# A change to a kernel

A Trainium2 kernel in Tile for eight cores. Each change is traced through the code before it is run; then its result is given, and at the end why.

## The inputs

From the reference program:

~~~python
kernel_name = 'mk_seq_postln_d1_jaxref_r8_66d5f3'
~~~

The reference program's inputs, by name, type and shape, before any split over the cores:

~~~text
L0_attn_x: bfloat16 [2, 2048, 128]
L0_attn_ln_gamma: bfloat16 [128]
L0_attn_ln_beta: bfloat16 [128]
L0_attn_in_proj_w: bfloat16 [512, 128]
L0_attn_conv_w: bfloat16 [256, 1, 4]
L0_attn_conv_b: bfloat16 [256]
L0_attn_x_proj_w: bfloat16 [96, 256]
L0_attn_dt_proj_w: bfloat16 [256, 64]
L0_attn_dt_proj_b: bfloat16 [256]
L0_attn_A_log: bfloat16 [256, 16]
L0_attn_D: bfloat16 [256]
L0_attn_out_proj_w: bfloat16 [128, 256]
L0_ffn_Wg: bfloat16 [128, 8]
L0_ffn_bg: bfloat16 [8]
L0_ffn_W1: bfloat16 [8, 128, 512]
L0_ffn_b1: bfloat16 [8, 512]
L0_ffn_W2: bfloat16 [8, 512, 128]
L0_ffn_b2: bfloat16 [8, 128]
~~~

## The kernel

This version passes the check below.

~~~python
import numpy as np
import ml_dtypes
import concourse.bass as bass
import concourse.tile as tile
from concourse import mybir
F32 = mybir.dt.float32
BF = mybir.dt.bfloat16
HF = mybir.dt.float16
ACTF = mybir.ActivationFunctionType
ALU = mybir.AluOpType
ALL8 = [list(range(8))]
def input_shard_spec():
    return {"L0_attn_x": ("core_a", None, None)}
def _tables():
    un = np.zeros((128, 4, 2, 128))
    red = np.zeros((128, 4, 2, 128))
    for b in range(2):
        for c in range(4):
            for h in range(2):
                for a in range(16):
                    for nh in range(2):
                        src = b * 64 + c * 16 + a
                        dst = nh * 64 + b * 32 + h * 16 + a
                        un[src, c, h, dst] = 1
                        red[dst, c, h, src] = 1
    first = np.zeros((128, 512))
    first[:, 0:128] = np.eye(128)
    first[:, 128:256] = 2 * np.eye(128)
    first[:, 256:320] = np.vstack([np.eye(64), np.eye(64)])
    first[:, 384:512] = np.eye(128, k=-1)
    first[0, 384:511] -= 1
    bf = ml_dtypes.bfloat16
    return first.astype(bf), un.reshape(128, 1024).astype(bf), red.reshape(128, 1024).astype(bf)
def kernel(tc, ins, outs):
    nc = tc.nc
    I = {k.replace("L0_attn_", "").replace("L0_ffn_", "f_"): v for k, v in ins.items()}
    I = {k: v[tuple(slice(None) for _ in v.shape)] for k, v in I.items()}
    out = outs[0][:, :, :]
    first_np, un_np, red_np = _tables()
    t_first = nc.inline_tensor(first_np, name="t_first")
    t_un = nc.inline_tensor(un_np, name="t_un")
    t_red = nc.inline_tensor(red_np, name="t_red")
    t_mask = nc.inline_tensor(np.array([[0.0], [1.0], [1.0], [1.0]], np.float32), name="t_mask")
    pid = nc.sync.partition_id()
    c = pid % 4
    from contextlib import ExitStack
    with ExitStack() as st:
        W = st.enter_context(tc.tile_pool(name="w", bufs=1))
        S = st.enter_context(tc.tile_pool(name="s", bufs=1))
        R = st.enter_context(tc.tile_pool(name="r", bufs=2))
        D = st.enter_context(tc.tile_pool(name="dr", bufs=1, space=bass.MemoryType.DRAM))
        PA = st.enter_context(tc.tile_pool(name="pa", bufs=2, space=bass.MemoryType.PSUM))
        PB = st.enter_context(tc.tile_pool(name="pb", bufs=2, space=bass.MemoryType.PSUM))
        PC = st.enter_context(tc.tile_pool(name="pc", bufs=1, space=bass.MemoryType.PSUM))
        PD = st.enter_context(tc.tile_pool(name="pd", bufs=2, space=bass.MemoryType.PSUM))
        PE_ = st.enter_context(tc.tile_pool(name="pe", bufs=1, space=bass.MemoryType.PSUM))
        xt = S.tile([128, 4, 128], BF, name="xt")
        xh = S.tile([12, 128], BF, name="xh")
        tab = W.tile([128, 512], BF, name="tab")
        w1p = W.tile([128, 8, 512], HF, name="w1p")
        pre = W.tile([128, 2], F32, name="pre")
        eps6 = W.tile([128, 1], F32, name="eps6")
        identb, id2, redA, shift = tab[:, 0:128], tab[:, 128:256], tab[:, 256:384], tab[:, 384:512]
        win = W.tile([128, 2, 2, 128], BF, name="win")
        cw = W.tile([128, 2, 4], BF, name="cw")
        vec = W.tile([128, 8], BF, name="vec")
        xpw = W.tile([96, 256], BF, name="xpw")
        dtw = W.tile([128, 2, 64], BF, name="dtw")
        opw = W.tile([128, 256], BF, name="opw")
        alog = W.tile([128, 8], BF, name="alog")
        unw = W.tile([128, 8, 128], BF, name="unw")
        redw = W.tile([128, 8, 128], BF, name="redw")
        maskt = W.tile([128, 1], F32, name="maskt")
        w1 = W.tile([128, 8, 512], BF, name="w1")
        w2 = W.tile([128, 8, 4, 128], BF, name="w2")
        b2 = W.tile([128, 8, 128], BF, name="b2")
        wg = W.tile([128, 8], BF, name="wg")
        wgf = W.tile([128, 8], F32, name="wgf")
        warm = W.tile([128, 512], BF, name="warm")
        identh = W.tile([128, 128], HF, name="identh")
        identf = W.tile([128, 128], F32, name="identf")
        xperm = W.tile([96, 96], BF, name="xperm")
        vecf = W.tile([128, 8], F32, name="vecf")
        ones_b = W.tile([128, 128], BF, name="ones_b")
        nhalf = W.tile([128, 8], F32, name="nhalf")
        dg = W.tile([128, 8, 128], BF, name="dg")
        wz = W.tile([128, 2, 128], HF, name="wz")
        xpt = W.tile([128, 2, 96], BF, name="xpt")
        dtt = W.tile([64, 2, 128], BF, name="dtt")
        owt = W.tile([128, 2, 128], BF, name="owt")
        A = W.tile([128, 8], F32, name="A")
        st6 = S.tile([128, 5, 6], F32, name="st6")
        mv = S.tile([128, 5, 2], F32, name="mv")
        rstd = S.tile([128, 5], F32, name="rstd")
        hT = S.tile([128, 4, 131], HF, name="hT")
        uc = S.tile([128, 2, 4, 128], HF, name="uc")
        sz = S.tile([128, 2, 4, 128], BF, name="sz")
        xd = S.tile([96, 512], HF, name="xd")
        dd = S.tile([128, 4, 2, 2, 128], BF, name="dd")
        uD = S.tile([128, 2, 4, 128], BF, name="uD")
        NA = 3
        ab = [S.tile([128, 8, 514], F32, name=f"ab{i}") for i in range(NA)]
        dbb = [S.tile([128, 8, 514], BF, name=f"dbb{i}") for i in range(2)]
        hsb = [S.tile([128, 8, 514], BF, name=f"hsb{i}") for i in range(2)]
        bcb = [S.tile([128, 2, 8, 512], HF, name=f"bcb{i}") for i in range(2)]
        zt = ab[2][:, 0:2, 2:514]
        xn = bcb[1][:, 0, 0:2, :].rearrange("p j t -> p (j t)")[:, 0:640].rearrange("p (k t) -> p k t", k=5)
        wconv = bcb[1][:, 1, 0:2, :].rearrange("p h (k d) -> p h k d", k=4)
        rc = [S.tile([128, 2, 2, 128], BF, name=f"rc{k}") for k in range(4)]
        bcd = [D.tile([32, 8, 128], HF, name=f"bcd{k}") for k in range(4)]
        yr = [S.tile([128, 256], BF, name=f"yr{k}") for k in range(4)]
        ev = [D.tile([8, 128, 128], BF, name=f"ev{k}") for k in range(4)]
        x1e = S.tile([128, 4, 129], F32, name="x1e")
        x1 = x1e[:, :, 0:128]
        x1T = S.tile([128, 4, 128], HF, name="x1T")
        acc = S.tile([128, 4, 128], F32, name="acc")
        wgt = S.tile([128, 4, 8], F32, name="wgt")
        fo = S.tile([128, 4, 128], BF, name="fo")
        shared = [t[:] for t in rc + bcd + yr + ev]
        EN = mybir.EngineType
        with tc.collective(replica_groups=ALL8, shared_outs=shared, sems=16) as cc, tc.manual_schedule(
            engines={EN.Pool, EN.DVE, EN.Activation, EN.PE, EN.SP}
        ):
            sm = cc.sems
            x = I["x"]
            ap = bass.AP
            nc.scalar.dma_start(out=cw[:], in_=I["conv_w"].rearrange("(h p) o k -> p h (o k)", p=128))
            nc.scalar.dma_start(out=tab[:], in_=t_first[:, :])
            nc.scalar.dma_start(out=win[:].rearrange("p q h m -> p (q h) m"), in_=I["in_proj_w"].rearrange("(g p) m -> p g m", p=128))
            v0 = x[0, bass.ds(c * 128, 128), :]
            nc.sync.dma_start(
                out=xt[:], in_=ap(v0.tensor, v0.offset, [[128, 128], [512 * 128, 4], [1, 128]], runtime_checks=v0.runtime_checks)
            )
            vh = x[0, bass.ds(c * 128 + 509, 3), :]
            nc.sync.dma_start(
                out=xh[3:12, :], in_=ap(vh.tensor, vh.offset, [[512 * 128, 3], [128, 3], [1, 128]], runtime_checks=vh.runtime_checks)
            )
            nc.sync.dma_start(out=xh[0:3, :], in_=x[0, bass.ds((c * 128 + 2045) % 2048, 3), :])
            nc.scalar.dma_start(out=xpw[:], in_=I["x_proj_w"][:, :])
            nc.scalar.dma_start(out=dtw[:], in_=I["dt_proj_w"].rearrange("(h p) m -> p h m", p=128))
            for i, nm in enumerate(["ln_gamma", "ln_beta"]):
                nc.gpsimd.dma_start(out=vec[:, i : i + 1], in_=I[nm].unsqueeze(1))
            for i, nm in enumerate(["conv_b", "dt_proj_b", "D"]):
                nc.gpsimd.dma_start(out=vec[:, 2 + 2 * i : 4 + 2 * i], in_=I[nm].rearrange("(h p) -> p h", p=128))
            nc.sync.dma_start(out=maskt[:], in_=t_mask[bass.ds(c, 1), :].to_broadcast([128, 1]))
            w2v = I["f_W2"].rearrange("e (q h) d -> h e q d", h=128)
            nc.sync.dma_start(out=unw[:].rearrange("p a b -> p (a b)"), in_=t_un[:, :])
            nc.sync.dma_start(out=w1[:], in_=I["f_W1"].rearrange("e d h -> d e h"))
            nc.sync.dma_start(out=w2[:, 0:4], in_=w2v[:, 0:4])
            for nh in range(2):
                for b in range(2):
                    va = I["A_log"][bass.ds(pid * 16, 16), nh * 8 : nh * 8 + 8]
                    nc.sync.dma_start(
                        out=alog[nh * 64 + b * 32 : nh * 64 + b * 32 + 32, :],
                        in_=ap(va.tensor, va.offset, [[128 * 16, 2], [16, 16], [1, 8]], runtime_checks=va.runtime_checks),
                    )
            nc.scalar.dma_start(out=opw[:], in_=I["out_proj_w"][:, :])
            nc.vector.memset(warm[:], 0.0)
            scr = [PD.tile([128, 512], F32, name="pd")[:]]
            def keep(n):
                for _ in range(n):
                    nc.tensor.matmul(scr[0], warm[:, 0:128], warm[:, 0 : scr[0].shape[-1]], start=scr[0].shape[-1] == 512, stop=scr[0].shape[-1] == 512, skip_group_check=True)
            keep(10)
            nc.gpsimd.memset(nhalf[:], -0.5)
            nc.gpsimd.memset(eps6[:], 1e-6)
            nc.scalar.activation(pre[:, 0:1], warm[:, 0:1], ACTF.Sqrt)
            nc.gpsimd.tensor_copy(vecf[:], vec[:])
            for t in ab:
                nc.gpsimd.memset(t[:, :, 0:2], 0.0)
            for t in dbb:
                nc.gpsimd.memset(t[:, :, 0:2], 0.0)
            nc.gpsimd.memset(ones_b[:], 1.0)
            nc.gpsimd.memset(x1e[:, :, 128:129], 1.0)
            nc.gpsimd.memset(b2[:], 0.0)
            nc.gpsimd.dma_start(out=w1p[127:128], in_=I["f_b1"].unsqueeze(0))
            nc.gpsimd.dma_start(out=wgf[127:128], in_=I["f_bg"].unsqueeze(0))
            nc.vector.tensor_copy(identh[:], identb)
            nc.vector.tensor_copy(identf[:], identb)
            nc.vector.tensor_copy(xperm[:, 0:64], identb[0:96, 0:64])
            nc.vector.tensor_copy(
                xperm[:, 64:96].rearrange("p (n q j) -> p n q j", n=2, q=2),
                identb[0:96, 64:96].rearrange("p (q n j) -> p n q j", n=2, q=2),
            )
            nc.vector.memset(mv[:, 4, :], 1.0)
            nc.vector.tensor_tensor(
                out=dg[:],
                in0=identb.unsqueeze(1).to_broadcast([128, 8, 128]),
                in1=cw[:].rearrange("p h k -> p (h k)").unsqueeze(2).to_broadcast([128, 8, 128]),
                op=ALU.mult,
            )
            for h in range(2):
                ps = PA.tile([128, 4, 128], F32, name="ps")
                nc.tensor.matmul(ps[:], win[:, 0, h, :], dg[:, 4 * h : 4 * h + 4, :], start=True, stop=True)
                if h == 0:
                    nc.scalar.copy(wconv[:, h], ps[:])
            pw_ = PC.tile([128, 4, 128], F32, name="py")
            for h in range(2):
                nc.tensor.matmul(pw_[:, h, :], win[:, 1, h, :], identb, start=True, stop=True)
            for k in range(4):
                nc.vector.bn_stats(st6[:, k, :], xt[:, k, :])
            nc.vector.bn_stats(st6[0:12, 4, :], xh[:])
            for k in range(4):
                nc.vector.bn_aggr(mv[:, k, :], st6[:, k, :])
            nc.vector.bn_aggr(mv[0:12, 4, :], st6[0:12, 4, :])
            nc.scalar.activation(rstd[:], mv[:, :, 1], ACTF.Sqrt, bias=eps6[:, 0:1])
            nc.scalar.copy(wconv[:, 1], ps[:])
            nc.vector.tensor_copy(wz[:], pw_[:, 0:2, :])
            nc.vector.reciprocal(rstd[:], rstd[:])
            pe1 = PE_.tile([128, 4, 128], F32, name="pe")
            for h in range(2):
                nc.tensor.matmul(pe1[:, h, 0:96], xpw[:, h * 128 : h * 128 + 128], xperm[0:96, 0:96], start=True, stop=True)
                nc.tensor.matmul(pe1[0:64, 2 + h, :], dtw[:, h, :], identb, start=True, stop=True)
            for h in range(2):
                nc.tensor.matmul(pw_[:, 2 + h, :], opw[:, h * 128 : h * 128 + 128], identb, start=True, stop=True)
            nc.scalar.copy(xpt[:], pe1[:, 0:2, 0:96])
            nc.scalar.copy(dtt[:], pe1[0:64, 2:4, :])
            nc.scalar.activation(pre[:, 1:2], warm[:, 0:1], ACTF.Silu)
            keep(4)
            for k in range(4):
                nc.vector.tensor_scalar(xn[:, k, :], xt[:, k, :], mv[:, k, 0:1], rstd[:, k : k + 1], ALU.subtract, ALU.mult)
            nc.vector.tensor_scalar(xn[0:12, 4, :], xh[:], mv[0:12, 4, 0:1], rstd[0:12, 4:5], ALU.subtract, ALU.mult)
            nc.vector.tensor_scalar_mul(owt[:], pw_[:, 2:4, :], 0.5)
            ps = PD.tile([128, 4, 128], F32, name="pd")
            for k in range(4):
                nc.tensor.matmul(ps[:, k, :], xn[:, k, :], identh[:], start=True, stop=True)
            ps2 = PE_.tile([128, 512], F32, name="pe")
            nc.tensor.matmul(ps2[:, 0:12], xn[0:12, 4, :], identh[0:12, 0:12], start=True, stop=True)
            keep(4)
            nc.vector.tensor_scalar(hT[:, 0:2, 3:131], ps[:, 0:2], vecf[:, 0:1], vecf[:, 1:2], ALU.mult, ALU.add)
            nc.scalar.activation(hT[:, 2:4, 3:131], ps[:, 2:4], ACTF.Identity, bias=vecf[:, 1:2], scale=vecf[:, 0:1])
            nc.vector.tensor_scalar(
                hT[:, :, 0:3], ps2[:, 0:12].rearrange("p (k t) -> p k t", k=4), vecf[:, 0:1], vecf[:, 1:2], ALU.mult, ALU.add
            )
            nc.vector.tensor_scalar_mul(hT[:, 0, 0:3], hT[:, 0, 0:3], maskt[:, 0:1])
            pz = [PC.tile([128, 512], F32, name="py"), PE_.tile([128, 512], F32, name="pe")]
            px = PD.tile([128, 512], F32, name="pd")
            n0 = n1 = 0
            def send_bc(k):
                return cc.remote_dma_broadcast_einops(
                    bcd[k][:], xd[64:96, k * 128 : k * 128 + 128], remote_sem=sm[k], repeat="R n t -> S n R t"
                )
            def send_rc(k):
                return cc.remote_dma_broadcast_einops(
                    rc[k][:].rearrange("p a b d -> p (a b d)"),
                    dd[:, k].rearrange("p a b d -> p (a b d)"),
                    remote_sem=sm[4 + k],
                    rearrange="R (S a) f -> S (R a) f",
                    sizes={"a": 16},
                )
            for h in range(2):
                nc.tensor.matmul(pz[h][:], wz[:, h, :], hT[:, :, 3:131], start=True, stop=True)
                nc.scalar.activation(zt[:, h], pz[h][:], ACTF.Tanh, scale=0.5)
                nc.vector.scalar_tensor_tensor(
                    sz[:, h].rearrange("p k t -> p (k t)"), zt[:, h], 1.0, pz[h][:], ALU.add, ALU.mult
                )
            pcv = [PA.tile([128, 4, 128], F32, name="ps") for _ in range(2)]
            for i in range(2):
                for h in range(2):
                    for kk in range(4):
                        nc.tensor.matmul(
                            pcv[i][:, 2 * h : 2 * h + 2],
                            wconv[:, h, kk, :],
                            hT[:, 2 * i : 2 * i + 2, kk : kk + 128],
                            start=(kk == 0),
                            stop=(kk == 3),
                        )
            for i in range(2):
                for h in range(2):
                    nc.scalar.activation(uc[:, h, 2 * i : 2 * i + 2], pcv[i][:, 2 * h : 2 * h + 2], ACTF.Silu, bias=vecf[:, 2 + h : 3 + h])
                for h in range(2):
                    nc.tensor.matmul(px[0:96, i * 256 : i * 256 + 256], xpt[:, h, :], uc[:, h, 2 * i : 2 * i + 2], start=(h == 0), stop=(h == 1))
                if i == 0:
                    nc.vector.tensor_copy(xd[64:96, 0:128], px[64:96, 0:128])
                    n0 = send_bc(0)
                nc.vector.tensor_copy(xd[0:64, i * 256 : i * 256 + 256], px[0:64, i * 256 : i * 256 + 256])
            nc.vector.tensor_copy(xd[64:96, 128:512], px[64:96, 128:512])
            for i in range(2):
                ps = PA.tile([128, 4, 128], F32, name="ps")
                for h in range(2):
                    nc.tensor.matmul(ps[:, 2 * h : 2 * h + 2], dtt[:, h, :], xd[0:64, i * 256 : i * 256 + 256], start=True, stop=True)
                for h in range(2):
                    nc.scalar.activation(dd[:, 2 * i : 2 * i + 2, 0, h, :], ps[:, 2 * h : 2 * h + 2], ACTF.Softplus, bias=vecf[:, 4 + h : 5 + h])
                nc.vector.tensor_tensor(
                    out=dd[:, 2 * i : 2 * i + 2, 1, :, :],
                    in0=dd[:, 2 * i : 2 * i + 2, 0, :, :],
                    in1=uc[:, :, 2 * i : 2 * i + 2, :].rearrange("p h k t -> p k h t"),
                    op=ALU.mult,
                )
                for k in (2 * i, 2 * i + 1):
                    n1 = send_rc(k)
                if i == 0:
                    for k in range(1, 4):
                        send_bc(k)
            for k in range(4):
                cc.wait_inc(sm[k], n0, acquire=[bcd[k][:]])
                cc.wait_inc(sm[4 + k], n1, acquire=[rc[k][:]])
            for h in range(2):
                nc.vector.tensor_scalar_mul(uD[:, h], uc[:, h], vecf[:, 6 + h : 7 + h])
            nc.vector.tensor_tensor(out=uD[:], in0=uD[:], in1=sz[:], op=ALU.mult)
            scr[0] = PD.tile([128, 512], F32, name="pd")[:]
            keep(7)
            nc.scalar.activation(A[:], alog[:], ACTF.Exp)
            nc.vector.tensor_scalar_mul(A[:], A[:], -1.0)
            def load_moe():
                nc.sync.dma_start(out=b2[0:1], in_=I["f_b2"].unsqueeze(0))
                nc.sync.dma_start(out=wg[:], in_=I["f_Wg"][:, :])
            def shift_w1(e):
                p = PA.tile([128, 512], F32, name="ps")
                nc.tensor.matmul(p[:], shift, w1[:, e, :], start=True, stop=True)
                nc.scalar.copy(w1p[0:127, e, :], p[0:127])
            def load_bc(k, q, lo=0, hi=8):
                bc = bcb[k % 2]
                for nh in range(2):
                    for b in range(2):
                        p0 = nh * 64 + b * 32
                        src = bcd[k][q * 8 + nh * 16 + lo : q * 8 + nh * 16 + hi, 4 * b : 4 * b + 4, :]
                        src = src.rearrange("n c t -> n (c t)").unsqueeze(0).to_broadcast([32, hi - lo, 512])
                        nc.sync.dma_start(out=bc[p0 : p0 + 32, q, lo:hi], in_=src)
            pdl = {}
            dut = {}
            pdu = {}
            def unperm_u(k):
                pdu[k] = PA.tile([128, 512], F32, name="ps")
                unperm_(k, 1, pdu[k])
                dut[k] = R.tile([128, 512], BF, name="du", bufs=4)
                nc.scalar.copy(dut[k][:], pdu[k][:])
            def unperm_d(k):
                pdl[k] = PB.tile([128, 512], F32, name="pb")
                unperm_(k, 0, pdl[k])
            def unperm_(k, q, pp):
                for c4 in range(4):
                    for h in range(2):
                        nc.tensor.matmul(
                            pp[:, c4 * 128 : c4 * 128 + 128], unw[:, c4 * 2 + h, :], rc[k][:, q, h, :], start=(h == 0), stop=(h == 1)
                        )
            def exp_(n):
                k, j = divmod(n, 8)
                nc.scalar.activation(ab[k % NA][:, j, 2:514], pdl[k][:], ACTF.Exp, scale=A[:, j : j + 1])
            def db(p, eng):
                k, q = divmod(p, 4)
                eng.tensor_tensor(
                    out=dbb[k % 2][:, 2 * q : 2 * q + 2, 2:514],
                    in0=dut[k][:].unsqueeze(1).to_broadcast([128, 2, 512]),
                    in1=bcb[k % 2][:, 0, 2 * q : 2 * q + 2],
                    op=ALU.mult,
                )
            def db1(j):
                nc.vector.tensor_tensor(out=dbb[0][:, j, 2:514], in0=dut[0][:], in1=bcb[0][:, 0, j], op=ALU.mult)
            def col(p):
                k, q = divmod(p, 4)
                if k:
                    nc.vector.tensor_copy(dbb[k % 2][:, 2 * q : 2 * q + 2, 1:2], hsb[(k - 1) % 2][:, 2 * q : 2 * q + 2, 513:514])
            def scan(n):
                k, j = divmod(n, 8)
                nc.vector.tensor_tensor_scan(hsb[k % 2][:, j], ab[k % NA][:, j], dbb[k % 2][:, j], 0.0, ALU.mult, ALU.add)
            def hc2(n):
                k, j = divmod(n, 8)
                nc.vector.tensor_tensor(
                    out=dbb[k % 2][:, j : j + 2, 2:514], in0=hsb[k % 2][:, j : j + 2, 2:514], in1=bcb[k % 2][:, 1, j : j + 2], op=ALU.mult
                )
            def hcs(ms):
                ms = list(ms)
                while ms:
                    if len(ms) > 1 and ms[1] == ms[0] + 1:
                        hc2(ms[0])
                        ms = ms[2:]
                    else:
                        hc(ms.pop(0), nc.vector)
            def hc(n, eng):
                k, j = divmod(n, 8)
                eng.tensor_tensor(out=dbb[k % 2][:, j, 2:514], in0=hsb[k % 2][:, j, 2:514], in1=bcb[k % 2][:, 1, j], op=ALU.mult)
            py = {}
            cnt = {}
            def red(n):
                k, j = divmod(n, 8)
                i = cnt.get(k, 0)
                cnt[k] = i + 1
                if n >= 29:
                    for h in range(2):
                        for c4 in range(4):
                            nc.tensor.matmul(
                                py[k][:, h * 128 : h * 128 + 128],
                                redw[:, c4 * 2 + h, :],
                                dbb[k % 2][:, j, 2 + c4 * 128 : 2 + c4 * 128 + 128],
                                start=False,
                                stop=(n == 31 and c4 == 3 and h == 1),
                                skip_group_check=True,
                            )
                    if n == 31:
                        ycopy(k, py[k])
                    return
                last = 7 if k < 3 else 4
                if i == 0:
                    py[k] = PC.tile([128, 512], F32, name="py")
                p = py[k]
                nc.tensor.matmul(p[:], redA, dbb[k % 2][:, j, 2:514], start=(i == 0), stop=(i == last))
                if i == last:
                    ya = R.tile([128, 512], BF, name="ya")
                    nc.scalar.copy(ya[:], p[:])
                    py[k] = ya
            def ycopy(k, p):
                ys = R.tile([128, 256], BF, name="ys")
                nc.scalar.copy(ys[:], p[:, 0:256])
                py[k] = ys
            def red2(k):
                p = PA.tile([128, 512], F32, name="ps") if k < 3 else PC.tile([128, 512], F32, name="py")
                for h in range(2):
                    for c4 in range(4):
                        nc.tensor.matmul(
                            p[:, h * 128 : h * 128 + 128],
                            redw[:, c4 * 2 + h, :],
                            py[k][:, c4 * 128 : c4 * 128 + 128],
                            start=(c4 == 0 and h == 0),
                            stop=(k < 3 and c4 == 3 and h == 1),
                            skip_group_check=True,
                        )
                if k == 3:
                    py[k] = p
                    return
                ycopy(k, p)
            def ysend(k):
                n = cc.remote_dma_broadcast_einops(yr[k][:], py[k][:], remote_sem=sm[8 + k], rearrange="R (S a) f -> S (R a) f", sizes={"a": 16})
                cc.wait_inc(sm[8 + k], n, acquire=[yr[k][:]])
            s3 = {}
            def s3a(k):
                yg = R.tile([128, 2, 128], BF, name="yg")
                nc.vector.tensor_tensor(out=yg[:], in0=yr[k][:].rearrange("p (h t) -> p h t", h=2), in1=sz[:, :, k, :], op=ALU.mult)
                s3[k] = (s3[k], yg)
            def s3a_pre(k):
                po = PE_.tile([128, 512], F32, name="pe")
                po = po[:, 0:128]
                nc.tensor.matmul(po, id2, xt[:, k, :], start=True, stop=False)
                for h in range(2):
                    nc.tensor.matmul(po, uD[:, h, k, :], owt[:, h, :], start=False, stop=False)
                s3[k] = po
            def s3a_pe(k):
                po, yg = s3[k]
                for h in range(2):
                    nc.tensor.matmul(po, yg[:, h, :], owt[:, h, :], start=False, stop=(h == 1))
                s3[k] = po
            def ln_stats(src):
                s6 = R.tile([128, 6], F32, name="s6")
                m2 = R.tile([128, 2], F32, name="m2")
                nc.vector.bn_stats(s6[:], src)
                nc.vector.bn_aggr(m2[:], s6[:])
                rs = R.tile([128, 1], F32, name="rs")
                nc.vector.tensor_scalar_add(rs[:], m2[:, 1:2], 1e-5)
                nc.gpsimd.tensor_tensor(out=rs[:], in0=rs[:], in1=nhalf[:, 0:1], op=ALU.pow)
                return m2, rs
            def s3b(k):
                s3[k] = (s3[k],) + ln_stats(s3[k])
            def s3c(k):
                po, m2, rs = s3[k]
                nc.vector.tensor_scalar(x1[:, k, :], po, m2[:, 0:1], rs[:, 0:1], ALU.subtract, ALU.mult)
            def s3c_pe(k):
                pt = PE_.tile([128, 512], F32, name="pe")[:, 0:128]
                nc.tensor.transpose(pt, x1e[:, k, 1:129], identf[:])
                x1Tf = R.tile([128, 128], F32, name="x1Tf")
                nc.scalar.copy(x1T[:, k, :], pt)
                nc.scalar.copy(x1Tf[:], pt)
                s3[k] = x1Tf
            def s3c_lg(k):
                x1Tf = s3[k]
                pg = PE_.tile([128, 512], F32, name="pe")
                nc.tensor.matmul(pg[:, 0:8], x1Tf[:], wgf[:], start=True, stop=True)
                s3[k] = pg
            def s3d(k):
                pg = s3[k]
                m8 = R.tile([128, 8], F32, name="m8")
                nc.vector.max(m8[:], pg[:, 0:8])
                nm = R.tile([128, 1], F32, name="nm")
                nc.vector.tensor_scalar_mul(nm[:], m8[:, 0:1], -0.5)
                s3[k] = (pg, m8, nm)
            def s3d_a(k):
                pg, m8, nm = s3[k]
                th = R.tile([128, 8], F32, name="th")
                nc.scalar.activation(th[:], pg[:, 0:8], ACTF.Tanh, bias=nm[:, 0:1], scale=0.5)
                lg = R.tile([128, 8], F32, name="lg")
                nc.scalar.copy(lg[:], pg[:, 0:8])
                pg = lg
                s3[k] = (pg, m8, th)
            def s3e(k):
                pg, m8, th = s3[k]
                dn = R.tile([128, 8], F32, name="dn")
                V = nc.vector
                ops = [
                    lambda: V.tensor_scalar(dn[:], th[:], -1.0, 1.0, ALU.mult, ALU.add),
                    lambda: V.reciprocal(dn[:], dn[:]),
                    lambda: V.scalar_tensor_tensor(ex[:], th[:], 1.0, dn[:], ALU.add, ALU.mult, accum_out=su[:]),
                    lambda: V.reciprocal(su[:], su[:]),
                    lambda: V.scalar_tensor_tensor(ex[:], pg[:, 0:8], m8[:, 1:2], ex[:], ALU.is_ge, ALU.mult),
                    lambda: V.tensor_scalar_mul(wgt[:, k, :], ex[:], su[:, 0:1]),
                ]
                ex = R.tile([128, 8], F32, name="ex")
                su = R.tile([128, 1], F32, name="su")
                drips.extend(ops)
            drips = []
            def drip():
                if drips:
                    drips.pop(0)()
            gts = {}
            pos = {}
            def moe1(k, e):
                moe1_pe(k, e)
                gelu(k, e)
            phs = {}
            def moe1_pe(k, e):
                ph = PA.tile([128, 4, 128], F32, name="ps")
                for q in range(4):
                    nc.tensor.matmul(ph[:, q, :], w1p[:, e, q * 128 : q * 128 + 128], x1T[:, k, :], start=True, stop=True)
                phs[k, e] = ph
            def gelu(k, e):
                ph = phs.pop((k, e))
                g = R.tile([128, 4, 128], BF, name="g", bufs=6)
                nc.scalar.activation(g[:], ph[:], ACTF.Gelu)
                gts[k, e] = g
            banks = []
            accp = []
            scaled = {}
            used = [0]
            owner = {}
            def moe2(k, e):
                if not banks:
                    banks.extend([PD.tile([128, 512], F32, name="pd"), PD.tile([128, 512], F32, name="pd"), PB.tile([128, 512], F32, name="pb")])
                i = used[0] % len(banks)
                if owner.get(i) in pos:
                    moe_dve(*owner[i])
                owner[i] = (k, e)
                po = banks[i][:, 0:128]
                used[0] += 1
                nc.tensor.matmul(po, ones_b[:], b2[:, e, :], start=True, stop=False)
                for q in range(4):
                    nc.tensor.matmul(po, gts[k, e][:, q, :], w2[:, e, q, :], start=False, stop=(q == 3))
                pos[k, e] = po
            def moe_pe(k, e):
                if e < 8:
                    moe1(k, e)
                if e >= 1:
                    moe2(k, e - 1)
            def moe_dve(k, e):
                if (k, e) not in pos:
                    return
                if on_act(k, e):
                    sc = R.tile([128, 128], HF, name="sc", bufs=4)
                    nc.scalar.activation(sc[:], pos.pop((k, e)), ACTF.Identity, scale=wgt[:, k, e : e + 1])
                    scaled[k, e] = sc
                    return
                src = x1[:, k, :] if e == 0 or (k, e) == (1, 6) else acc[:, k, :]
                nc.vector.scalar_tensor_tensor(
                    acc[:, k, :], pos.pop((k, e)), wgt[:, k, e : e + 1], src, ALU.mult, ALU.add
                )
            def on_act(k, e):
                return k == 0 or (k == 1 and e < 6)
            def moe_acc(k, e):
                o = accp[0][:, k * 128 : k * 128 + 128]
                nc.tensor.matmul(o, identh[:], scaled[k, e][:], start=(e == 0), stop=(k == 1 and e == 5), skip_group_check=True)
                if k == 0 and e == 7:
                    nc.tensor.matmul(o, identf[:], x1[:, k, :], start=False, stop=True, skip_group_check=True)
            def facc(k):
                return accp[0][:, k * 128 : k * 128 + 128] if k < 1 else acc[:, k, :]
            def fin_a(k):
                V = nc.vector
                s6 = R.tile([128, 6], F32, name="s6")
                m2 = R.tile([128, 2], F32, name="m2")
                rs = R.tile([128, 1], F32, name="rs")
                def last():
                    V.tensor_scalar_add(rs[:], m2[:, 1:2], 1e-5)
                    nc.gpsimd.tensor_tensor(out=rs[:], in0=rs[:], in1=nhalf[:, 0:1], op=ALU.pow)
                ops = [lambda: V.bn_stats(s6[:], facc(k)), lambda: V.bn_aggr(m2[:], s6[:]), last]
                if k == 1:
                    ops.insert(0, lambda: V.tensor_tensor(out=acc[:, 1, :], in0=acc[:, 1, :], in1=accp[0][:, 128:256], op=ALU.add))
                fins.extend(ops)
                s3[k] = (m2, rs)
            fins = []
            ov = out.rearrange("b (k c p) d -> k b c (p d)", k=4, c=4, p=128)
            def fin_b(k):
                m2, rs = s3[k]
                nc.vector.tensor_scalar(fo[:, k, :], facc(k), m2[:, 0:1], rs[:, 0:1], ALU.subtract, ALU.mult)
            def fin_c(k):
                n = cc.remote_dma_broadcast_einops(ev[k][:], fo[:, k, :], remote_sem=sm[12 + k], repeat="R p f -> S R p f")
                cc.wait_inc(sm[12 + k], n, acquire=[ev[k][:]])
                nc.sync.dma_start(out=ov[k], in_=ev[k][:].rearrange("(b c) p f -> b c (p f)", b=2))
            load_bc(0, 0, 0, 2)
            load_bc(0, 0, 2, 4)
            load_bc(0, 0, 4, 8)
            load_bc(0, 1, 0, 4)
            load_bc(0, 1, 4, 8)
            load_bc(1, 0)
            nc.sync.dma_start(out=redw[:].rearrange("p a b -> p (a b)"), in_=t_red[:, :])
            load_bc(1, 1)
            unperm_u(0)
            unperm_d(0)
            db1(0)
            for n in range(8):
                exp_(n)
                if n == 3:
                    unperm_u(1)
                    unperm_d(1)
            for n in range(8, 16):
                exp_(n)
                if n == 9:
                    unperm_u(2)
                    unperm_d(2)
            for n in range(16, 24):
                exp_(n)
                if n == 17:
                    unperm_u(3)
            load_moe()
            for p in range(1, 4):
                db(p, nc.gpsimd)
            slots = {}
            pslots = {}
            mslots = {}
            def put(n, f, *a):
                slots.setdefault(n, []).append((f, a))
            def putp(n, f, *a):
                pslots.setdefault(n, []).append((f, a))
            for k in range(3):
                putp((12, 19, 27)[k], s3a_pre, k)
            for k, tt in ((0, (13, 14, 15, 17, 18, 18, 19, 20, 20)), (1, (20, 21, 22, 23, 24, 24, 25, 26, 26)), (2, (28, 29, 29, 30, 99, 99, 99, 99, 99))):
                for f, p_, n in zip((s3a, s3a_pe, s3b, s3c, s3c_pe, s3c_lg, s3d, s3d_a, s3e), (0, 1, 0, 0, 1, 1, 0, 1, 0), tt):
                    (putp if p_ else put)(n, f, k)
            seq = [(k, e) for k in range(4) for e in range(8)]
            mcount = {19: 1, 20: 1, 21: 1, 22: 2, 23: 1, 24: 2, 25: 1, 26: 2, 27: 1, 28: 1, 29: 2, 30: 1}
            aslots = {}
            cslots = {}
            i = 0
            for n in sorted(mcount):
                for _ in range(mcount[n]):
                    mslots.setdefault(n, []).append(i)
                    if i >= 2 and on_act(*seq[i - 2]):
                        at = max(n + 1, 23 + 6 * seq[i - 2][0])
                        aslots.setdefault(at, []).append(seq[i - 2])
                        cslots.setdefault(at + 1, []).append(seq[i - 2])
                    i += 1
            def moe_pos(i):
                if i < 32:
                    moe1(*seq[i])
                if i >= 2:
                    moe2(*seq[i - 2])
            on_pool = {8, 16, 20, 24, 25, 26, 27, 28, 30}
            pool_q = []
            dve_q = []
            red_q = []
            for n in range(32):
                k, j = divmod(n, 8)
                if n % 2 == 0 and n // 2 + 4 < 16:
                    db(n // 2 + 4, nc.gpsimd)
                for m in [m for m in pool_q if m <= n - 1]:
                    hc(m, nc.gpsimd)
                    pool_q.remove(m)
                if n == 10:
                    unperm_d(3)
                if n % 2 and (n + 1) // 2 < 16:
                    col((n + 1) // 2)
                scan(n)
                if n == 0:
                    db1(1)
                    load_bc(2, 0)
                drip()
                (pool_q if n in on_pool else dve_q).append(n)
                red_q.append(n)
                if j == 7:
                    hcs(dve_q)
                    dve_q = []
                for f, a_ in pslots.get(n, ()):
                    if f is s3d_a:
                        f(*a_)
                for m in [m for m in red_q if m not in dve_q and m <= n - 3 - (m in on_pool) * (3 if n < 24 else 1) or (n == 30 and m < 29) or (n == 31 and m < 30)]:
                    if m == 29:
                        red2(3)
                    red(m)
                    red_q.remove(m)
                if 10 <= n < 18:
                    exp_(n + 14)
                    shift_w1(n - 10)
                if n == 16:
                    pw = PA.tile([128, 512], F32, name="ps")
                    nc.tensor.matmul(pw[:, 0:8], shift, wg[:], start=True, stop=True)
                    nc.scalar.copy(wgf[0:127], pw[0:127, 0:8])
                if n < 15:
                    keep(2)
                elif n == 15:
                    accp.append(PB.tile([128, 512], F32, name="pb"))
                    nc.tensor.matmul(accp[0][:], warm[:, 0:128], warm[:], start=True, stop=True, skip_group_check=True)
                    scr[0] = accp[0][:, 256:512]
                for f, a_ in pslots.get(n, ()):
                    if f in (s3a_pe, s3c_pe):
                        f(*a_)
                for k_, e in cslots.get(n, ()):
                    moe_acc(k_, e)
                for k_, e in aslots.get(n, ()):
                    moe_dve(k_, e)
                for i in mslots.get(n, ()):
                    moe_pos(i)
                if n == 31:
                    s3c_pe(2)
                if j == 0 and k >= 1:
                    for m in [m for m in red_q if m < n]:
                        red(m)
                        red_q.remove(m)
                if j == 1 and k >= 1:
                    red2(k - 1)
                for f, a_ in pslots.get(n, ()):
                    if f not in (s3d_a, s3a_pe, s3c_pe):
                        f(*a_)
                for f, a_ in slots.get(n, ()):
                    f(*a_)
                if 15 <= n < 26:
                    keep(2)
                drip()
                lag = 2 if n < 6 else 1
                ms = [m for m in dve_q if m <= n - lag]
                if ms and (len(ms) > 1 or ms[0] + 1 in on_pool or ms[0] <= n - 3 or n >= 29):
                    hcs(ms)
                    dve_q = [m for m in dve_q if m not in ms]
                drip()
                if j == 2 and k >= 1:
                    ysend(k - 1)
                if n == 10:
                    load_bc(2, 1)
                    load_bc(3, 0)
                if n in (13, 15):
                    e = n - 9
                    nc.sync.dma_start(out=w2[:, e : e + 2], in_=w2v[:, e : e + 2])
                if j == 7 and k == 1:
                    load_bc(3, 1)
            for m in red_q:
                red(m)
            ysend(3)
            s3c_lg(2)
            fin_a(0)
            while fins:
                fins.pop(0)()
            moe1(*seq[16])
            s3d(2)
            s3d_a(2)
            banks.append(PC.tile([128, 512], F32, name="py"))
            for q in (32, 33):
                for k, e in cslots.get(q, ()):
                    moe_acc(k, e)
                for k, e in aslots.get(q, ()):
                    moe_dve(k, e)
            def m1(i):
                if i < 32:
                    moe1(*seq[i])
            def m2_(i):
                moe2(*seq[i - 2])
            def ms(i):
                if not on_act(*seq[i - 2]):
                    moe_dve(*seq[i - 2])
            def pos_(i):
                m1(i)
                m2_(i)
                ms(i)
            def mix(a_):
                n = min(len(fins), len(drips))
                while drips or fins:
                    if drips:
                        drips.pop(0)()
                    if fins:
                        fins.pop(0)()
            def m1p(i):
                moe1_pe(*seq[i])
            def m1g(i):
                gelu(*seq[i])
            tail = [
                (m2_, 16), (ms, 16), (s3e, 2), (mix, 0), (m1, 17), (m2_, 17), (s3a_pre, 3), (ms, 17), (s3a, 3), (fin_b, 0), (fin_c, 0),
                (m1, 18), (m2_, 18), (ms, 18),
                (m1, 19), (m2_, 19), (s3a_pe, 3), (s3b, 3), (ms, 19),
                (m1, 20), (m2_, 20), (s3c, 3), (ms, 20),
                (m1, 21), (m2_, 21), (ms, 21),
                (m1, 22), (m2_, 22), (ms, 22),
                (m1p, 23), (s3c_pe, 3), (m1g, 23), (m2_, 23), (ms, 23),
                (m1, 24), (s3c_lg, 3), (s3d, 3), (s3d_a, 3), (m2_, 24),
                (fin_a, 1), (s3e, 3), (mix, 0), (ms, 24), (m1, 25), (fin_b, 1), (fin_c, 1),
                (m2_, 25), (ms, 25), (fin_a, 2), (m1, 26), (m2_, 26), (ms, 26), (mix, 0),
                (m1, 27), (m2_, 27), (ms, 27),
                (pos_, 28), (fin_b, 2), (fin_c, 2),
                (pos_, 29), (pos_, 30), (pos_, 31), (pos_, 32), (pos_, 33),
                (fin_a, 3), (mix, 0), (fin_b, 3), (fin_c, 3),
            ]
            for f, a_ in tail:
                f(a_)
~~~

## The check

Each version is built for the chip and then run in the instruction-level simulator with its race detector on. The run must end, and the outputs must be finite and agree with the reference within bounds. A version can fail by a data race, a semaphore race, a deadlock, NaN or inf, wrong values, a read of memory that it has not written, or a refusal by the build. The simulator fills memory that was never written with NaN and refuses most reads of bytes that still belong to an earlier tile. Tile gives a tile its slot at its first write; tiles of one tag take their slots in the order in which the code first writes them, while other ready work may be reordered; a deadlock over slots is found when the kernel is built.

## Change 1, to the kernel above

~~~diff
--- before.py
+++ after.py
@@ -349,7 +349,7 @@
             def col(p):
                 k, q = divmod(p, 4)
                 if k:
-                    nc.vector.tensor_copy(dbb[k % 2][:, 2 * q : 2 * q + 2, 1:2], hsb[(k - 1) % 2][:, 2 * q : 2 * q + 2, 513:514])
+                    nc.scalar.copy(dbb[k % 2][:, 2 * q : 2 * q + 2, 1:2], hsb[(k - 1) % 2][:, 2 * q : 2 * q + 2, 513:514])
             def scan(n):
                 k, j = divmod(n, 8)
                 nc.vector.tensor_tensor_scan(hsb[k % 2][:, j], ab[k % NA][:, j], dbb[k % 2][:, j], 0.0, ALU.mult, ALU.add)
@@ -422,10 +422,11 @@
                 n = cc.remote_dma_broadcast_einops(yr[k][:], py[k][:], remote_sem=sm[8 + k], rearrange="R (S a) f -> S (R a) f", sizes={"a": 16})
                 cc.wait_inc(sm[8 + k], n, acquire=[yr[k][:]])
             s3 = {}
+            ygs = {}
             def s3a(k):
                 yg = R.tile([128, 2, 128], BF, name="yg")
                 nc.vector.tensor_tensor(out=yg[:], in0=yr[k][:].rearrange("p (h t) -> p h t", h=2), in1=sz[:, :, k, :], op=ALU.mult)
-                s3[k] = (s3[k], yg)
+                ygs[k] = yg
             def s3a_pre(k):
                 po = PE_.tile([128, 512], F32, name="pe")
                 po = po[:, 0:128]
@@ -434,7 +435,7 @@
                     nc.tensor.matmul(po, uD[:, h, k, :], owt[:, h, :], start=False, stop=False)
                 s3[k] = po
             def s3a_pe(k):
-                po, yg = s3[k]
+                po, yg = s3[k], ygs[k]
                 for h in range(2):
                     nc.tensor.matmul(po, yg[:, h, :], owt[:, h, :], start=False, stop=(h == 1))
                 s3[k] = po
@@ -616,8 +617,8 @@
             def putp(n, f, *a):
                 pslots.setdefault(n, []).append((f, a))
             for k in range(3):
-                putp((12, 19, 27)[k], s3a_pre, k)
-            for k, tt in ((0, (13, 14, 15, 17, 18, 18, 19, 20, 20)), (1, (20, 21, 22, 23, 24, 24, 25, 26, 26)), (2, (28, 29, 29, 30, 99, 99, 99, 99, 99))):
+                putp((12, 21, 28)[k], s3a_pre, k)
+            for k, tt in ((0, (13, 14, 15, 18, 19, 19, 20, 21, 21)), (1, (20, 21, 22, 23, 24, 25, 26, 27, 27)), (2, (28, 29, 29, 30, 99, 99, 99, 99, 99))):
                 for f, p_, n in zip((s3a, s3a_pe, s3b, s3c, s3c_pe, s3c_lg, s3d, s3d_a, s3e), (0, 1, 0, 0, 1, 1, 0, 1, 0), tt):
                     (putp if p_ else put)(n, f, k)
             seq = [(k, e) for k in range(4) for e in range(8)]
@@ -651,9 +652,9 @@
                     pool_q.remove(m)
                 if n == 10:
                     unperm_d(3)
-                if n % 2 and (n + 1) // 2 < 16:
-                    col((n + 1) // 2)
                 scan(n)
+                if n % 2 and 4 <= (n + 5) // 2 < 16:
+                    col((n + 5) // 2)
                 if n == 0:
                     db1(1)
                     load_bc(2, 0)
@@ -685,7 +686,7 @@
                     nc.tensor.matmul(accp[0][:], warm[:, 0:128], warm[:], start=True, stop=True, skip_group_check=True)
                     scr[0] = accp[0][:, 256:512]
                 for f, a_ in pslots.get(n, ()):
-                    if f in (s3a_pe, s3c_pe):
+                    if f in (s3a_pre, s3a_pe, s3c_pe):
                         f(*a_)
                 for k_, e in cslots.get(n, ()):
                     moe_acc(k_, e)
@@ -702,7 +703,7 @@
                 if j == 1 and k >= 1:
                     red2(k - 1)
                 for f, a_ in pslots.get(n, ()):
-                    if f not in (s3d_a, s3a_pe, s3c_pe):
+                    if f not in (s3d_a, s3a_pre, s3a_pe, s3c_pe):
                         f(*a_)
                 for f, a_ in slots.get(n, ()):
                     f(*a_)
~~~

### Trace

1. The diff in order.
   - `col`: the carry copy moves from `nc.vector.tensor_copy` to `nc.scalar.copy`. It reads `hsb` column 513 and writes `dbb` column 1.
   - `ygs`: `s3a` stores `yg` under its own name instead of pairing it in `s3[k]`, and `s3a_pe` reads both.
   - Slots: `s3a_pre` goes from (12, 19, 27) to (12, 21, 28). For k=0, steps from `s3c` onward move to 18, 19, 19, 20, 21, 21. For k=1, `s3c_lg`, `s3d`, `s3d_a`, `s3e` move to 25, 26, 27, 27.
   - Main loop: `col((n + 1) // 2)` before `scan(n)` becomes `col((n + 5) // 2)` after it, with the bound `4 <= ... < 16`.
   - Dispatch: `s3a_pre` moves into the early `pslots` loop and out of the late one. Tag `pe` (one buffer) is touched.

2. Does every carry still get written? Odd n gives p=(n+5)/2: n=3 gives 4, n=13 gives 9, n=25 gives 15, and n=27 gives 16, which is cut off. So p=4..15 each occur once. The old code called p=1..15, and `if k:` made p<4 do nothing. The set is the same.

3. Is the source written before each copy? For p, `col` reads `hsb[(k-1)%2]` at j=2q, 2q+1, written by scans 2p-8 and 2p-7, that is n-3 and n-2.
   - n=3, p=4: scans 0 and 1.
   - n=13, p=9: scans 10 and 11.
   - n=25, p=15: scans 22 and 23.

   All precede in program order. The consumer is scan 2p=n+5, also after. Source rows are overwritten by scans 2p+8 and 2p+9, later still. The data flow is right.

4. Could the early write destroy a value an older scan still needs? `dbb[k % 2]` column 1 at j was last read by scan 8(k-2)+j. For p=8 at n=11 those are scans 0 and 1; for p=12 at n=19, scans 8 and 9. Both are long past. `db`, `hc` and `hc2` write only `2:514`, so they neither overwrite the carry nor lose anything. `dbb` columns 0:2 were zeroed once, and column 0 stays 0. With `ab` zero in columns 0:2, the scan state at column 1 equals the carry. Correct.

5. Is the new operand legal on ScalarE? It is an SBUF to SBUF copy of [128, 2, 1] bf16. Starts are at element multiples, as the Trainium skill's SBUF page requires, partitions start at 0, and PSUM is not involved. The skill's ScalarE page gives fp32 internal compute, so a bf16 copy is exact, and copy sits in every table set. The new ACT-to-DVE edge through `dbb` is between tiles that Tile tracks, so the scan gets its wait.

6. Can the ACT queue and the DVE queue block each other? `col` waits for scan n-2 and scan n+5 waits for `col`. Data edges all point backward in program order, so a cycle needs a slot whose release lies later in the program. The single-buffer tag is `pe`; it is walked next.

7. Writes of tag `pe` in the main loop, in order:
   - `s3a_pre(0)` at 12; last reader `s3c(0)` at 18.
   - `s3c_pe(0)` at 19, read by two ACT copies in the same call.
   - `s3c_lg(0)` at 19, in the late loop; read by `s3d(0)` at 20 and `s3d_a(0)` at the front of 21.
   - `s3a_pre(1)` at 21, in the early loop, after that front `s3d_a`; last read by `s3c(1)` at 23.
   - `s3c_pe(1)` at 24, then `s3c_lg(1)` at 25, read at 26 and at the front of 27.
   - `s3a_pre(2)` at 28, last read by `s3c(2)` at 30; then `s3c_pe(2)` at 31.

   Each tile's last access precedes the next first write. The old placement of `s3a_pre(1)` at 19, ahead of `s3d_a(0)` at 20, relied on a later release; the new one does not. No cycle here.

8. Does `s3[k]` hold the expected thing each time? For k=1, `s3a` runs at 20 before `s3a_pre` at 21, which the old tuple could not have borne; with `ygs[1]` it only needs its own entry. At 21 the list order is `s3a_pre(1)` (put first), then `s3a_pe(1)`, and both are in the early filter, so `s3[1]` is `po` when unpacked. For k=2: pre at 28, `s3a` at 28, pe at 29. For k=3 the tail runs pre, `s3a`, pe. Each `pslots` entry matches exactly one filter, so nothing runs twice or is skipped. `yr[1]` arrives from `ysend(1)` at 18, before `s3a(1)` at 20.

9. Do the moved steps still feed the expert stage? `moe1(0,0)` is at 19 and reads `x1T[:, 0]`. `s3c_pe(0)` is also at 19, and the early loop precedes `mslots`. `x1` was written by `s3c(0)` at the end of 18. For k=1, `moe1(1,0)` is i=8 at n=25, and `s3c_pe(1)` is at 24. Closed.

10. Are the gates in `wgt` written before the first scaled read? `s3e(0)` at 21 queues six drips. The two later `drip()` calls in 21 take ops 1 and 2, three in 22 take 3 to 5, and the first in 23 takes op 6, the write of `wgt[:, 0, :]`. `aslots` for k=0 start at max(n+1, 23)=23 and run after that drip. For k=1: `s3e` at 27, ops 1 and 2 at 27, 3 to 5 at 28, op 6 at the first drip of 29; `aslots` start at 29, later in the iteration. Exactly in time both times.

11. Could `moe2` evict a bank early and call `moe_dve` before the gate? Three banks rotate. (0,0), (0,1), (0,2) fill them at 21, 22, 22, and all three are popped at 23 before (0,3) takes bank 0. (1,0), (1,1), (1,2) are placed at 26, 27, 28 in banks 2, 0, 1, and popped at 29 before (1,3). At 27, bank 0's owner (0,6) was popped at 26; at 28, bank 1's owner (0,7) was popped at 27. No early eviction.

12. Rings of two in `R`: `m2` and `rs` of `s3b(0)` at 15 live until 18, with the next `s3b` at 22. `m8`, `th`, `lg` of k=0 finish by 23 and those of k=1 start at 26; k=1 finishes at 29 and k=2 starts after the loop. `yg(0)` is read at 14. No ring wraps onto a live tile.

13. Weighing: the riskiest access is the ACT write of `dbb` column 1 five scans ahead. It is closed by its source being scans n-3 and n-2, and by the older scan of that row lying well behind. The tightest count, `wgt` at 23 and 29, holds through the first `drip()`. No fault was met, so the forecast is that it passes.

Verdict before the run: it passes the check (chance of passing: 93 in 100).

### Result

The version passed the check.

## Why change 1 passed

A near version deadlocked:

~~~text
concourse.bass_interp.DeadlockException: Deadlock detected!
Tile pe_753 (needed by I-754, InstMatmult from kernel.py::465) is waiting for a slot of tag 'pe' (without tag= or offset=, a tile's tag is its name) of pool 'pe' (bufs=1); all of that tag's slots are held by pe_749.
If the tiles on a line above must be live at the same time, raise bufs= for their tag or give some of them another tag.
Core 0, ins I-755, InstMatmult from kernel.py::162 deadlocked waiting for instruction I-754, InstMatmult from kernel.py::465 to start in instruction I-755
[cut]
~~~

From that version to this one:

~~~diff
--- before.py
+++ after.py
@@ -423,8 +423,9 @@
                 cc.wait_inc(sm[8 + k], n, acquire=[yr[k][:]])
             s3 = {}
+            ygs = {}
             def s3a(k):
                 yg = R.tile([128, 2, 128], BF, name="yg")
                 nc.vector.tensor_tensor(out=yg[:], in0=yr[k][:].rearrange("p (h t) -> p h t", h=2), in1=sz[:, :, k, :], op=ALU.mult)
-                s3[k] = (s3[k], yg)
+                ygs[k] = yg
             def s3a_pre(k):
                 po = PE_.tile([128, 512], F32, name="pe")
@@ -435,5 +436,5 @@
                 s3[k] = po
             def s3a_pe(k):
-                po, yg = s3[k]
+                po, yg = s3[k], ygs[k]
                 for h in range(2):
                     nc.tensor.matmul(po, yg[:, h, :], owt[:, h, :], start=False, stop=(h == 1))
@@ -617,5 +618,5 @@
                 pslots.setdefault(n, []).append((f, a))
             for k in range(3):
-                putp((12, 19, 27)[k], s3a_pre, k)
+                putp((12, 21, 28)[k], s3a_pre, k)
             for k, tt in ((0, (13, 14, 15, 18, 19, 19, 20, 21, 21)), (1, (20, 21, 22, 23, 24, 25, 26, 27, 27)), (2, (28, 29, 29, 30, 99, 99, 99, 99, 99))):
                 for f, p_, n in zip((s3a, s3a_pe, s3b, s3c, s3c_pe, s3c_lg, s3d, s3d_a, s3e), (0, 1, 0, 0, 1, 1, 0, 1, 0), tt):
@@ -686,5 +687,5 @@
                     scr[0] = accp[0][:, 256:512]
                 for f, a_ in pslots.get(n, ()):
-                    if f in (s3a_pe, s3c_pe):
+                    if f in (s3a_pre, s3a_pe, s3c_pe):
                         f(*a_)
                 for k_, e in cslots.get(n, ()):
@@ -703,5 +704,5 @@
                     red2(k - 1)
                 for f, a_ in pslots.get(n, ()):
-                    if f not in (s3d_a, s3a_pe, s3c_pe):
+                    if f not in (s3d_a, s3a_pre, s3a_pe, s3c_pe):
                         f(*a_)
                 for f, a_ in slots.get(n, ()):
~~~

The delicate place is tag `pe` in pool `PE_`, with `bufs=1`. `s3a_pre(1)` opens a tile that lives until `s3c(1)` at trip 23. Three `pe` users of k=0 and k=1 meet around trips 19 to 21.

In the near version `putp((12, 19, 27)[k], s3a_pre, k)` put `s3a_pre(1)` in the late loop of trip 19, listed ahead of `s3c_lg(0)`, also at 19. The matmul of `s3c_lg` then needed the slot. The holder could be released only after `s3a_pe(1)`, at trip 21, and later readers had run. That matmul stands behind the blocked one on PE, whose order the manual schedule fixes: a cycle. The message fits: `pe_753` at `kernel.py::465` is the `pg` matmul, I-755 is the next `keep` matmul, and `pe_749` is the tile of `s3a_pre(1)`, the only `pe` tile first written between `s3c_pe(0)` and that matmul; its three matmuls fill the numbers from 750 to 752.

Here `(12, 21, 28)` opens the tile only after `s3d_a(0)`, the last reader of `pg`, which the front of trip 21 issues. The early filter `(s3a_pre, s3a_pe, s3c_pe)` keeps `s3a_pre(1)` ahead of `s3a_pe(1)` in that trip, and `ygs` lets `s3a(1)` run at 20 before `s3[1]` exists.

The kernel before the change had `s3a_pre(1)` at 19 too, but `s3c_lg(0)` at 18 came first. The rule comes from the code's `bufs=1` and the message.

On a chip. No chip run of this version is shown, and a pass in the simulator leaves that open.

The trace in hindsight. The forecast was right. Step 7 decided it, walking `pe` tile by tile and finding every last access ahead of the next first write; step 8 closed the ordering of `s3[1]` and `ygs[1]`.

Step 6 is false in "The single-buffer tag is `pe`": `py` in pool `PC` also has `bufs=1` and is used by `red`. Its calls are not altered by the change. The recounted slots, carries, banks and drips in steps 2 to 4 and 7 to 12 agree with the code.

Step 13 named the ScalarE carry copy the riskiest access, while the near run broke on the `pe` slot. The pass shows the carry copy sound in the simulator. No step rested on left-out lines.

To carry over. When steps that open tiles of a one-buffer PSUM tag are moved between loop trips, list every first write of that tag in issue order and check that each holder's last reader needs no instruction queued on the same engine behind the next first write.
